# A change to a kernel

A Trainium2 kernel in Tile. Each change is traced through the code before it is run; then its result is given, and at the end why.

## The reference

~~~python
import numpy as np
import jax
import jax.numpy as jnp
def _softmax(x, axis=-1):
    return jax.nn.softmax(x, axis=axis)
def _gelu(x):
    return jax.nn.gelu(x, approximate=True)
def _silu(x):
    return jax.nn.silu(x)
def _sigmoid(x):
    return jax.nn.sigmoid(x)
def _layernorm(x, axis=-1, eps=1e-5):
    m = jnp.mean(x, axis=axis, keepdims=True)
    v = jnp.var(x, axis=axis, keepdims=True)
    return (x - m) / jnp.sqrt(v + eps)
def _scatter_add(tgt, idx, src, axis=0):
    return tgt.at[idx].add(src)
def _segment_sum(src, seg, n):
    return jax.ops.segment_sum(src, seg, n)
kernel_name = 'mk_conv_preact_d2_conv_nchw256_f8a961'
def setup_inputs(seed: int = 0):
    np.random.seed(seed)
    _w = jnp.asarray
    def _rec_inputs():
        import jax
        import jax.numpy as jnp
        _gk = jax.random.key(seed)
        x = -0.0002928 + 1 * jax.random.normal(jax.random.fold_in(_gk, 1), (4, 256, 64, 64), jnp.float32)
        return x
    x = _rec_inputs()
    def _L0_conv_setup():
        import jax, jax.numpy as jnp
        import numpy as np
        from jax import lax
        NUM_HEADS = 8
        HEAD_DIM = 32
        DIM = NUM_HEADS * HEAD_DIM
        SR = 2
        B, H, W = (4, 64, 64)
        key = jax.random.key(seed)
        ks = jax.random.split(key, 6)
        x = jax.random.normal(ks[0], (B, DIM, H, W), dtype=jnp.float32)
        Wq = jax.random.normal(ks[1], (DIM, DIM), dtype=jnp.float32) * (1.0 / np.sqrt(DIM))
        Wk = jax.random.normal(ks[2], (DIM, DIM, SR, SR), dtype=jnp.float32) * (1.0 / np.sqrt(DIM * SR * SR))
        Wv = jax.random.normal(ks[3], (DIM, DIM, SR, SR), dtype=jnp.float32) * (1.0 / np.sqrt(DIM * SR * SR))
        rel_h = jax.random.normal(ks[4], (1, NUM_HEADS, HEAD_DIM, 1, H // SR), dtype=jnp.float32)
        rel_w = jax.random.normal(ks[5], (1, NUM_HEADS, HEAD_DIM, W // SR, 1), dtype=jnp.float32)
        return {'x': x, 'Wq': Wq, 'Wk': Wk, 'Wv': Wv, 'rel_h': rel_h, 'rel_w': rel_w}
    _L0_conv_all = _L0_conv_setup()
    _L0_conv_in = {k: v for k, v in _L0_conv_all.items() if k in ('Wq', 'Wk', 'Wv', 'rel_h', 'rel_w', )}
    del _L0_conv_all
    def _L1_conv_setup():
        import jax, jax.numpy as jnp
        import numpy as np
        from jax import lax
        DIM = 256
        NUM_HEADS = 8
        AREA = 4
        HEAD_DIM = DIM // NUM_HEADS
        def _conv1x1(x, w, b):
            return jnp.einsum('bchw,oc->bohw', x, w) + b[None, :, None, None]
        def _dwconv7(x, w, b):
            y = lax.conv_general_dilated(x, w, window_strides=(1, 1), padding=[(3, 3), (3, 3)], dimension_numbers=('NCHW', 'OIHW', 'NCHW'), feature_group_count=x.shape[1])
            return y + b[None, :, None, None]
        key = jax.random.key(seed)
        ks = jax.random.split(key, 7)
        B, C, H, W = (4, DIM, 64, 64)
        x = jax.random.normal(ks[0], (B, C, H, W), dtype=jnp.float32)
        s = 0.02
        w_qkv = jax.random.normal(ks[1], (3 * C, C), dtype=jnp.float32) * s
        b_qkv = jnp.zeros((3 * C,), dtype=jnp.float32)
        w_pe = jax.random.normal(ks[2], (C, 1, 7, 7), dtype=jnp.float32) * s
        b_pe = jnp.zeros((C,), dtype=jnp.float32)
        w_proj = jax.random.normal(ks[3], (C, C), dtype=jnp.float32) * s
        b_proj = jnp.zeros((C,), dtype=jnp.float32)
        return {'x': x, 'w_qkv': w_qkv, 'b_qkv': b_qkv, 'w_pe': w_pe, 'b_pe': b_pe, 'w_proj': w_proj, 'b_proj': b_proj}
    _L1_conv_all = _L1_conv_setup()
    _L1_conv_in = {k: v for k, v in _L1_conv_all.items() if k in ('w_qkv', 'b_qkv', 'w_pe', 'b_pe', 'w_proj', 'b_proj', )}
    del _L1_conv_all
    return {
        "x": x,
        "L0_conv_Wq": _L0_conv_in["Wq"],
        "L0_conv_Wk": _L0_conv_in["Wk"],
        "L0_conv_Wv": _L0_conv_in["Wv"],
        "L0_conv_rel_h": _L0_conv_in["rel_h"],
        "L0_conv_rel_w": _L0_conv_in["rel_w"],
        "L1_conv_w_qkv": _L1_conv_in["w_qkv"],
        "L1_conv_b_qkv": _L1_conv_in["b_qkv"],
        "L1_conv_w_pe": _L1_conv_in["w_pe"],
        "L1_conv_b_pe": _L1_conv_in["b_pe"],
        "L1_conv_w_proj": _L1_conv_in["w_proj"],
        "L1_conv_b_proj": _L1_conv_in["b_proj"],
    }
def reference(x, L0_conv_Wq, L0_conv_Wk, L0_conv_Wv, L0_conv_rel_h, L0_conv_rel_w, L1_conv_w_qkv, L1_conv_b_qkv, L1_conv_w_pe, L1_conv_b_pe, L1_conv_w_proj, L1_conv_b_proj):
    import jax
    import jax.numpy as jnp
    def _L0_conv_ref(x, Wq, Wk, Wv, rel_h, rel_w):
        import jax, jax.numpy as jnp
        import numpy as np
        from jax import lax
        NUM_HEADS = 8
        HEAD_DIM = 32
        DIM = NUM_HEADS * HEAD_DIM
        SR = 2
        B, H, W = (4, 64, 64)
        b, c, h, w = x.shape
        nh, hd = (NUM_HEADS, HEAD_DIM)
        scale = hd ** (-0.5)
        dn = ('NCHW', 'OIHW', 'NCHW')
        q = jnp.einsum('oc,bchw->bohw', Wq, x).reshape(b, nh, hd, h * w)
        k = lax.conv_general_dilated(x, Wk, window_strides=(SR, SR), padding='VALID', dimension_numbers=dn).reshape(b, nh, hd, -1)
        v = lax.conv_general_dilated(x, Wv, window_strides=(SR, SR), padding='VALID', dimension_numbers=dn).reshape(b, nh, hd, -1)
        attn = jnp.einsum('bhdn,bhdm->bhnm', q, k)
        pos = (rel_h + rel_w).reshape(nh, hd, -1)
        attn = attn + jnp.einsum('bhdn,hdm->bhnm', q, pos)
        attn = jax.nn.softmax(attn * scale, axis=-1)
        out = jnp.einsum('bhdm,bhnm->bhdn', v, attn).reshape(b, c, h, w)
        return out
    def _L1_conv_ref(x, w_qkv, b_qkv, w_pe, b_pe, w_proj, b_proj):
        import jax, jax.numpy as jnp
        import numpy as np
        from jax import lax
        DIM = 256
        NUM_HEADS = 8
        AREA = 4
        HEAD_DIM = DIM // NUM_HEADS
        def _conv1x1(x, w, b):
            return jnp.einsum('bchw,oc->bohw', x, w) + b[None, :, None, None]
        def _dwconv7(x, w, b):
            y = lax.conv_general_dilated(x, w, window_strides=(1, 1), padding=[(3, 3), (3, 3)], dimension_numbers=('NCHW', 'OIHW', 'NCHW'), feature_group_count=x.shape[1])
            return y + b[None, :, None, None]
        B, C, H, W = x.shape
        N = H * W
        nh, hd, area = (NUM_HEADS, HEAD_DIM, AREA)
        Na = N // area
        Ba = B * area
        qkv = _conv1x1(x, w_qkv, b_qkv)
        qkv = qkv.reshape(B, 3 * C, N).transpose(0, 2, 1)
        qkv = qkv.reshape(Ba, Na, nh, 3, hd)
        q = qkv[:, :, :, 0, :]
        k = qkv[:, :, :, 1, :]
        v = qkv[:, :, :, 2, :]
        scale = jnp.asarray(hd, x.dtype) ** (-0.5)
        attn = jnp.einsum('bihd,bjhd->bhij', q, k) * scale
        attn = jax.nn.softmax(attn, axis=-1)
        out = jnp.einsum('bhij,bjhd->bihd', attn, v)
        out = out.reshape(B, N, C)
        v_full = v.reshape(B, N, C)
        out = out.reshape(B, H, W, C).transpose(0, 3, 1, 2)
        v_full = v_full.reshape(B, H, W, C).transpose(0, 3, 1, 2)
        out = out + _dwconv7(v_full, w_pe, b_pe)
        return _conv1x1(out, w_proj, b_proj)
    def _gn(v, G=32, eps=1e-5):
        B_, C_, H_, W_ = v.shape
        g = v.reshape(B_, G, C_ // G, H_, W_)
        m = jnp.mean(g, axis=(2, 3, 4), keepdims=True)
        s = jnp.var(g, axis=(2, 3, 4), keepdims=True)
        return ((g - m) / jnp.sqrt(s + eps)).reshape(v.shape)
    def _ln_c(v, eps=1e-6):
        m = jnp.mean(v, axis=1, keepdims=True)
        s = jnp.var(v, axis=1, keepdims=True)
        return (v - m) / jnp.sqrt(s + eps)
    def _ln_t(v, eps=1e-5):
        m = jnp.mean(v, axis=-1, keepdims=True)
        s = jnp.var(v, axis=-1, keepdims=True)
        return (v - m) / jnp.sqrt(s + eps)
    def _to_tokens(v):
        B_, C_, H_, W_ = v.shape
        return v.reshape(B_, C_, H_ * W_).transpose(0, 2, 1)
    def _from_tokens(t, like):
        B_, C_, H_, W_ = like.shape
        return t.transpose(0, 2, 1).reshape(B_, C_, H_, W_)
    x = x + _L0_conv_ref(_gn(x), L0_conv_Wq, L0_conv_Wk, L0_conv_Wv, L0_conv_rel_h, L0_conv_rel_w)
    x = x + _L1_conv_ref(_gn(x), L1_conv_w_qkv, L1_conv_b_qkv, L1_conv_w_pe, L1_conv_b_pe, L1_conv_w_proj, L1_conv_b_proj)
    return x
~~~

## The kernel

This version passes the check below. Parts that the changes do not touch are left out, as marked.

~~~python
from collections import deque
from contextlib import ExitStack
import concourse.bass as bass
import concourse.tile as tile
from concourse import mybir
from concourse.masks import make_identity
from concourse._compat import with_exitstack
FP = mybir.dt.float32
I32 = mybir.dt.int32
AF = mybir.ActivationFunctionType
ALU = mybir.AluOpType
AX = mybir.AxisListType
P = 128
B, C, HH, WW = 4, 256, 64, 64
N = HH * WW
CT = C // P
NH, HD = 8, 32
NAREA = 4
TA = N // NAREA
RA = HH // NAREA
MK = 1024
NKT = MK // P
CH = 512
NCH = N // CH
RC = CH // WW
HALO = 3
# ... lines 27 to 29 left out
XP = WW + 8
BAND = HH // 2 + 2 * HALO
BROWS = 42
# ... lines 33 to 58 left out
):
    nc = tc.nc
    V, S, G, T = nc.vector, nc.scalar, nc.gpsimd, nc.tensor
    const = ctx.enter_context(tc.tile_pool(name="const", bufs=1))
    pool = ctx.enter_context(tc.tile_pool(name="work", bufs=1))
    psum = ctx.enter_context(tc.tile_pool(name="psum", bufs=1, space=bass.MemoryType.PSUM))
    dram = ctx.enter_context(tc.tile_pool(name="dram", bufs=1, space=bass.MemoryType.DRAM))
    xv = x.rearrange("b (t p) n -> b p t n", p=P)
    ov = out.rearrange("b (t p) n -> b p t n", p=P)
    xmid = [[dram.tile([P, CT, CH], FP, name=f"xmid_{b}_{c}") for c in range(NCH)] for b in range(B)]
    attd = [[dram.tile([P, CT, CH], FP, name=f"attd_{b}_{c}") for c in range(NCH)] for b in range(B - 1)]
    vals = dram.tile([HH + 2 * HALO + BROWS - BAND, C, B, XP], FP, name="vals")
    conv = dram.tile([C, B, N], FP, name="conv")
    bands = dram.tile([C // TC, 9, BROWS + HH // 2 - 1, TC], FP, name="bands")
    def chunk_tile(name):
        return pool.tile([P, CT, CH], FP, tag="chunk", name=name, bufs=6)
# ... lines 75 to 81 left out
    wq0_sb = const.tile([P, CT, C], FP, name="wq0_sb")
    wk0_sb = const.tile([P, CT, 4, C], FP, name="wk0_sb")
    wv0_sb = const.tile([P, CT, 4, C], FP, name="wv0_sb")
    wqkv_sb = const.tile([P, CT, 3, C], FP, name="wqkv_sb")
    wp_sb = const.tile([P, CT, C], FP, name="wp_sb")
# ... lines 87 to 89 left out
    relh_sb = const.tile([P, CT, 32], FP, name="relh_sb")
    relw_sb = const.tile([P, CT, 32], FP, name="relw_sb")
    nc.sync.dma_start(relh_sb, relh.rearrange("(t p) j -> p t j", p=P))
    nc.sync.dma_start(relw_sb, relw.rearrange("(t p) j -> p t j", p=P))
    nc.sync.dma_start(wqkv_sb, wqkv.rearrange("(t p) k o -> p t k o", p=P))
    nc.sync.dma_start(wp_sb, wproj.rearrange("(t p) o -> p t o", p=P))
    bqkv_sb = const.tile([P, 3, CT], FP, name="bqkv_sb")
    nc.sync.dma_start(bqkv_sb, bqkv.rearrange("k (t p) -> p k t", p=P))
    bpe_sb = const.tile([P, CT], FP, name="bpe_sb")
    nc.sync.dma_start(bpe_sb, bpe.rearrange("(t p) -> p t", p=P))
    bproj_sb = const.tile([P, CT], FP, name="bproj_sb")
    nc.sync.dma_start(bproj_sb, bproj.rearrange("(t p) -> p t", p=P))
    bpv_sb = const.tile([P, CT], FP, name="bpv_sb")
    V.tensor_add(bpv_sb, bpe_sb, bqkv_sb[:, 2, :])
# ... lines 104 to 120 left out
    vouts = [const.tile([P, CT, RC, XP], FP, name=f"vout_{n}") for n in range(2)]
    for vout in vouts:
        G.memset(vout, 0.0)
    sums = const.tile([P, 2, len(BLOCKS) * UNITS], FP, name="sums")
    def product(out, lhsT, rhs, start, stop):
        for i in range(4):
            cols = slice(HD * i, HD * i + HD)
# ... lines 128 to 142 stand in the diff
            advance()
        return made[key]
    stats, norms = {}, {}
    def stats_of(key):
        if key not in stats:
            stats[key] = pool.tile([P, CT, NCH, 6], FP, tag="st", name=f"st_{key[0]}{key[1]}", bufs=2)
        return stats[key]
    def plan_norm(key, g, j):
        name = f"{key[0]}{key[1]}"
        made = {}
        def aggregate():
            for tag, cols in (("mv", 2), ("gmean", 1), ("dev", 1), ("gvar", 1)):
                shape = [P, CT, cols] if cols > 1 else [P, CT]
                made[tag] = pool.tile(shape, FP, tag=tag, name=f"{tag}_{name}", bufs=2)
            mv = made["mv"]
            for t in range(CT):
                V.bn_aggr(out=mv[:, t, :], in_=stats[key][:, t].rearrange("p c s -> p (c s)"))
        def means():
            mv, mean, dev = made["mv"], made["gmean"], made["dev"]
            ps = ps_pair(f"gm_{name}")[:, 0, :CT]
            T.matmul(ps, lhsT=gmat, rhs=mv[:, :, 0], start=True, stop=True)
            S.copy(mean, ps)
# ... lines 165 to 167 left out
        def variances():
            ps = ps_pair(f"gv_{name}")[:, 0, :CT]
            T.matmul(ps, lhsT=gmat, rhs=made["dev"], start=True, stop=True)
            S.activation(made["gvar"], ps, AF.Identity, bias=eps)
            norm = pool.tile([P, 2, CT], FP, tag="norm", name=f"norm_{name}", bufs=8)
            shift, rstd = norm[:, 0, :], norm[:, 1, :]
            G.tensor_tensor(rstd, made["gvar"], neghalf, ALU.pow)
            G.tensor_tensor(shift, made["gmean"], rstd, ALU.mult)
            G.tensor_scalar(shift, shift, -1.0, None, ALU.mult)
            norms[key] = shift, rstd
        at(g, j, aggregate)
        at(g, j + 1, means)
        at(g, j + 3, variances)
    def normalize(key, dst, src, t):
        shift, rstd = norms[key]
        S.activation(dst, src, AF.Identity, bias=shift[:, t : t + 1], scale=rstd[:, t : t + 1])
    qs, ks, vs, atts, dens, avs = {}, {}, {}, {}, {}, {}
    def k_tile(key):
        return pool.tile([P, 2, MK], FP, tag="k", name="k_" + "_".join(map(str, key)), bufs=2)
    def v_tile(key):
        return pool.tile([P, NKT, C], FP, tag="v", name="v_" + "_".join(map(str, key)), bufs=2)
    def scores(unit, j):
        q, k = unit[1](), unit[2]()
        p = [pool.tile([P, 2, CH], FP, tag="p", name="p", bufs=10) for _ in range(2)]
        pairs = [ps_pair("s"), ps_pair("s")]
        for h in range(4):
            rows = slice(HD * h, HD * h + HD)
            T.matmul(
                pairs[h // 2][:, h % 2, :], lhsT=k[rows, unit[0], j * P : (j + 1) * P], rhs=q[rows, :],
                start=True, stop=True,
            )
        for i in range(2):
            S.activation(p[i], pairs[i], AF.Exp, scale=SCALE)
        return p
    def weighted(unit, j, p, av):
        v = unit[3]()
        for h in range(4):
            T.matmul(
                av[HD * h : HD * h + HD, :], lhsT=v[:, j, unit[0] * P + HD * h : unit[0] * P + HD * h + HD],
# ... lines 207 to 213 stand in the diff
            )
    def divide(g, unit):
        den_sb = pool.tile([P, CH], FP, tag="den", name="den_sb", bufs=1)
        few = pool.tile([P, 2, CH // HD], FP, tag="few", name="few", bufs=2)
        rows = dram.tile([4, CH], FP, tag="rows", name=f"rows_{g}", bufs=4)
        S.copy(den_sb, dens.pop(g))
        if g == len(units) - 1:
            rb = pool.tile([P, CH], FP, tag="p", name="rb", bufs=10)
            V.reciprocal(rb, den_sb)
            V.tensor_mul(unit[4]()[:, unit[0], :], avs.pop(g), rb)
            V.tensor_reduce(sums[:, 0, g : g + 1], den_sb, AX.X, ALU.add)
            V.tensor_reduce(sums[:, 1, g : g + 1], rb, AX.X, ALU.add)
            return
        nc.sync.dma_start(rows, den_sb[0:P:HD, :])
        nc.sync.dma_start(few[:, 0, :], rows.rearrange("h (q n) -> (h q) n", n=CH // HD))
        made = {}
        def reciprocals():
            rb = made["rb"] = pool.tile([P, CH], FP, tag="rb", name="rb", bufs=1)
            recs = dram.tile([4, CH], FP, tag="recs", name=f"recs_{g}", bufs=4)
            V.reciprocal(few[:, 1, :], few[:, 0, :])
            V.tensor_reduce(sums[:, :, g], few, AX.X, ALU.add)
            nc.sync.dma_start(recs.rearrange("h (q n) -> (h q) n", n=CH // HD), few[:, 1, :])
            for h in range(4):
                nc.sync.dma_start(rb[HD * h : HD * h + HD, :], recs[h : h + 1, :].to_broadcast([HD, CH]))
        def multiply():
            V.tensor_mul(unit[4]()[:, unit[0], :], avs.pop(g), made["rb"])
        at(g + 1, 5, reciprocals)
        at(g + 2, 1, multiply)
    def att_of(key):
        if key not in atts:
            atts[key] = pool.tile([P, CT, CH], FP, tag="att", name="att_" + "_".join(map(str, key)), bufs=1)
        return atts[key]
    def plan_a(b, u, prep):
        key = ("A", b)
# ... lines 248 to 251 left out
        def add_stats(c):
            for t in range(CT):
                V.bn_stats(out=stats_of(key)[:, t, c, :], in_=seen[c][:, t, :])
        taps = {}
        def load(a):
            areas[a] = [first[2 * a + half] if b == 0 else load_chunk(b, 2 * a + half, "xa") for half in range(2)]
        def make_taps(a):
            h = pool.tile([P, CT, TA], FP, tag="h", name=f"taps_{b}_{a}", bufs=3)
            taps[a] = h.rearrange("p t (u w n) -> p t u w n", u=2, w=2)
            for half, part in enumerate(areas.pop(a)):
                pixels = part.rearrange("p t (i u j w) -> p t u w i j", u=2, w=2, j=32)
                for t in range(CT):
                    for i in range(2):
                        normalize(
                            key,
# ... lines 267 to 338 stand in the diff
            V.tensor_add(xcs[c], xcs[c], atts["A", b, c])
        def store_chunk(c):
            xc = xcs.pop(c)
            for t in range(CT):
                V.bn_stats(out=stats_of(("B", b))[:, t, c, :], in_=xc[:, t, :])
            nc.sync.dma_start(xmid[b][c], xc)
        for c in range(NCH):
# ... lines 346 to 352 stand in the diff
        return [
            (
                n % 2,
                lambda n=n: need(qs, ("A", b, n // 2))[:, n % 2, :],
                lambda: need(ks, key),
                lambda: need(vs, key),
                lambda n=n: att_of(("A", b, n // 2)),
# ... lines 360 to 362 left out
    def plan_b(b, u):
        key = ("B", b)
        hs = {}
        def load(a):
            hs[a] = pool.tile([P, CT, TA], FP, tag="h", name=f"h1_{b}_{a}", bufs=3)
            for half in range(2):
                nc.sync.dma_start(hs[a][:, :, half * CH : (half + 1) * CH], xmid[b][2 * a + half])
        def norm(a):
# ... lines 371 to 435 stand in the diff
            cv = chunk_tile(f"cv_{b}_{c}")
            nc.sync.dma_start(cv, conv[:, b, c * CH : (c + 1) * CH].rearrange("(t p) n -> p t n", p=P))
            att = None
            if b < B - 1:
                att = chunk_tile(f"at_{b}_{c}")
                nc.sync.dma_start(att, attd[b][c])
            rest[c] = cv, att
        def add_conv(c):
            cv, att = rest[c]
            if att is None:
# ... lines 446 to 470 stand in the diff
                at(g, j + 1, lambda c=c: store_att(c))
# ... lines 472 to 483 stand in the diff
                lambda n=n: need(qs, ("B", b, n // 2))[:, n % 2, :],
                lambda n=n: need(ks, ("B", b, n // 4)),
                lambda n=n: need(vs, ("B", b, n // 4)),
                lambda n=n: att_of(("B", b, n // 2)),
            )
            for n in range(UNITS)
        ]
    def plan_zeros(g):
        def zeros():
            zero = pool.tile([P, 8 * B * XP], FP, tag="rows", name="zero", bufs=2)
            V.memset(zero, 0.0)
            for lo, hi in ((0, 3), (67, 71), (71, 74)):
                nc.sync.dma_start(
                    vals[lo:hi].rearrange("r c b x -> (r c b x)").rearrange("(p n) -> p n", n=8 * B * XP),
                    zero[: (hi - lo) * C // 8],
# ... lines 499 to 501 left out
        def taps():
            tap = pool.tile([NTAP, C], FP, tag="cout", name="tap", bufs=2)
            nc.sync.dma_start(tap, wpe.rearrange("c k -> k c"))
            for n in range(7):
                nc.sync.dma_start(
                    bands[:, :7, BAND - 1 - n, :].rearrange("k x c -> x k c"),
                    tap[7 * n : 7 * n + 7, :].rearrange("x (k c) -> x k c", c=TC),
                )
        at(g, 0, zeros)
        at(g, 2, taps)
    def plan_values(b, c, start):
        made = {}
        def load():
            made["h"] = chunk_tile(f"hv_{b}_{c}")
            nc.sync.dma_start(made["h"], xmid[b][c])
# ... lines 517 to 546 stand in the diff
        def load():
            row, size = C * B * XP, 4 * B * XP
            made["x"] = xs = pool.tile([3 * BROWS, 2, 4, B, XP], FP, tag="rows", name=f"rows_{n}", bufs=2)
            for half in range(2):
                for s in range(3):
                    nc.sync.dma_start(
                        xs[s * BROWS : (s + 1) * BROWS, half].rearrange("p c b x -> p (c b x)")[:, : size - s],
                        bass.AP(
                            tensor=vals.tensor, offset=vals.offset + (1 - half) * (HH // 2) * row + n * size + s,
                            ap=[[row, BROWS], [1, size - s]],
                        ),
                    )
            k, part = divmod(4 * n, TC)
            if part == 0:
                band = band_tiles[k] = pool.tile([3 * BROWS, 3, HH // 2, TC], FP, tag="band", name=f"band_{k}", bufs=2)
                step = (BROWS + HH // 2 - 1) * TC
                for s in range(3):
                    nc.sync.dma_start(
                        band[s * BROWS : (s + 1) * BROWS].rearrange("p g y c -> p g (y c)"),
                        bass.AP(
                            tensor=bands.tensor, offset=bands.offset + (9 * k + s) * step,
                            ap=[[TC, BROWS], [3 * step, 3], [1, HH // 2 * TC]],
                        ),
# ... lines 570 to 576 stand in the diff
                        c = 2 * (m // 2) + i
                        T.matmul(
# ... lines 579 to 586 stand in the diff
                nc.sync.dma_start(
                    conv[4 * n + 2 * ch : 4 * n + 2 * ch + 2].rearrange("i b (y x) -> y (i b) x", x=WW),
                    out[HH * ch : HH * (ch + 1)],
# ... lines 590 to 596 stand in the diff
    ends = {}
    for i, (layer, b) in enumerate(BLOCKS):
        u = i * UNITS
        if layer == "A":
            units += plan_a(b, u, u - UNITS)
            ends[b] = u + UNITS
            plan_norm(("B", b), u + UNITS + 1, 7)
# ... lines 604 to 606 left out
    for b in range(B):
        for c in range(NCH):
            plan_values(b, c, ends[b] + 2.0 + (0.4 if b == B - 1 else 1.5) * c)
    for n in range(C // 4):
        plan_conv(n, begin + pace * n)
    later, now = {}, [0]
    def soon(steps, f):
# ... lines 614 to 622 stand in the diff
            advance()
    engines = mybir.EngineType
    ctx.enter_context(
        tc.manual_schedule(engines={engines.PE, engines.Activation, engines.DVE, engines.Pool, engines.SP})
    )
    def sum_up(g, j, ps):
        for i in range(2):
            if j:
                soon(1, lambda i=i: V.tensor_add(ps[0][i], ps[0][i], ps[j][i]))
        if j == NKT - 1:
            soon(2, lambda: divisors(g, ps[0]))
            soon(2, lambda: divide(g, units[g]))
    before = None
    last = len(units) * NKT
    while now[0] < last or plan or later or side:
        g, j = divmod(now[0], NKT)
        if now[0] < last:
            if j == 0:
# ... lines 641 to 655 stand in the diff
                av = psum.tile([P, CH], FP, tag="av", name="av", bufs=1)
            sum_up(g, j, ps)
            before = units[g], j, ps[j], av
        for f in later.pop(now[0], []):
            f()
# ... lines 661 to 665 left out
    ps = ps_pair("count")[0:1, 0, 0:1]
    T.matmul(ps, lhsT=least, rhs=ones[:, 0:1], start=True, stop=True)
    V.tensor_scalar(bad, ps, -1.0, float(P), ALU.mult, ALU.add)
class PairUnit:
    def __init__(self, group, qd, s):
        self.group, self.qd, self.s = group, qd, s
# ... lines 672 to 688 left out
):
    nc = tc.nc
    V, S, G, T = nc.vector, nc.scalar, nc.gpsimd, nc.tensor
    const = ctx.enter_context(tc.tile_pool(name="gconst", bufs=1))
    pool = ctx.enter_context(tc.tile_pool(name="gwork", bufs=1))
    psum = ctx.enter_context(tc.tile_pool(name="gpsum", bufs=1, space=bass.MemoryType.PSUM))
    xv = x.rearrange("b (t p) n -> b p t n", p=P)
    ov = out.rearrange("b (t p) n -> b p t n", p=P)
# ... lines 697 to 703 left out
    wq0_sb = const.tile([P, CT, C], FP, name="wq0_sb")
    wk0_sb = const.tile([P, CT, 4, C], FP, name="wk0_sb")
    wv0_sb = const.tile([P, CT, 4, C], FP, name="wv0_sb")
    wqkv_sb = const.tile([P, CT, 3, C], FP, name="wqkv_sb")
    wp_sb = const.tile([P, CT, C], FP, name="wp_sb")
# ... lines 709 to 711 left out
    relh_sb = const.tile([P, CT, 32], FP, name="relh_sb")
    relw_sb = const.tile([P, CT, 32], FP, name="relw_sb")
# ... lines 714 to 719 left out
    bqkv_sb = const.tile([P, 3, CT], FP, name="bqkv_sb")
# ... lines 721 to 723 left out
    bproj_sb = const.tile([P, CT], FP, name="bproj_sb")
# ... lines 725 to 744 left out
    def ps_small(name):
        return psum.tile([P, CH], FP, tag="m", name=name, bufs=1)
    def ps_wide(name):
        return psum.tile([P, 2, CH], FP, tag="s", name=name, bufs=3)
# ... lines 749 to 795 left out
        for kt in tiles:
# ... lines 797 to 801 left out
        for kt in range(NKT):
# ... lines 803 to 806 left out
    def spread_heads(tiles, cols, ps, bias):
        for i in range(4):
            dst = tiles[i % 2][64 * (i // 2) : 64 * (i // 2) + 32, cols]
            rows = slice(32 * i, 32 * i + 32)
# ... lines 811 to 816 left out
    def project_heads(tiles, cols, w, h, hcols, bias, name, wide=False):
        ps = ps_any(name, wide)
# ... lines 819 to 822 left out
        qt, half = n // 2, n % 2
# ... lines 824 to 836 left out
        V.tensor_reduce(u.nm, u.mx, AX.X, ALU.max, negate=True)
    def max_rows(u):
        ps = ps_small("nm_rows")
# ... lines 840 to 847 left out
    def probs(u, kt):
        s = ps_wide("s_exp")
        for i in range(2):
            rows = slice(64 * i, 64 * i + 33)
# ... lines 852 to 856 left out
        S.activation(p, s, AF.Exp, scale=SCALE)
# ... lines 858 to 911 left out
    def layer0(b, xs):
# ... lines 913 to 917 left out
        ks = [k_tiles(f"k0_{qd}") for qd in range(2)]
        v = v_tile(f"v0")
        for a in range(NAREA):
            h = pool.tile([P, CT, RP * WW], FP, tag="h", name=f"h_0kv_{a}", bufs=2)
            taps = h[:, :, :TA].rearrange("p t (u w n) -> p t u w n", u=2, w=2)
# ... lines 923 to 929 left out
            for qd in range(2):
# ... lines 931 to 940 left out
                for i in range(4):
                    rows = slice(32 * i, 32 * i + 32)
# ... lines 943 to 957 left out
        hs, qs, atts = {}, {}, {}
        def make_h(a):
            hs[a] = normed(xs, mean, rstd, a * RA, (a + 1) * RA, f"0_{a}")
        def make_q(g, wide=False):
            c, qd = g // 2, g % 2
            qs[g] = pair_tiles("q", CH, 4, f"q0_{g}")
            project_heads(
                qs[g], slice(0, CH), wq0_sb[:, :, qd * P : (qd + 1) * P], hs[c // 2],
                slice((c % 2) * CH, (c % 2 + 1) * CH), None, f"q0ps_{g}", wide,
            )
# ... lines 968 to 975 left out
        def finish(c):
            add_stats(st1, xs[c // 2], c // 2, c % 2)
# ... lines 978 to 981 left out
        side = {u: [] for u in range(2 * ngroups)}
# ... lines 983 to 995 left out
    def layer1(b, xs, st):
        mean, rstd = group_stats(st, f"1")
        hs, qs, ks, vs, atts, pads, accs = {}, {}, {}, {}, {}, {}, {}
# ... lines 999 to 1005 left out
        def make_q(g, wide=False):
            a, half, qd = g // 4, g // 2 % 2, g % 2
            qs[g] = pair_tiles("q", CH, 4, f"q1_{g}")
            project_heads(
                qs[g], slice(0, CH), wqkv_sb[:, :, 0, qd * P : (qd + 1) * P], hs[a],
                own(a, half * CH, CH), bqkv_sb[:, 0, qd : qd + 1], f"q1ps_{g}", wide,
            )
        def make_k(a, qd, half, wide=False):
            if half == 0:
                ks[a, qd] = k_tiles(f"k1_{a}_{qd}")
            project_heads(
                ks[a, qd], slice(half * CH, (half + 1) * CH), wqkv_sb[:, :, 1, qd * P : (qd + 1) * P],
                hs[a], own(a, half * CH, CH), bqkv_sb[:, 1, qd : qd + 1],
                f"k1ps_{a}_{qd}_{half}", wide,
            )
        def make_v(a, m, wide=False):
            if m == 0:
                vs[a] = v_tile(f"v1_{a}")
            ps = ps_any(f"v1ps_{a}_{m}", wide)
            for n in range(2):
                for t in range(CT):
                    T.matmul(
                        ps[:, n * C : (n + 1) * C], lhsT=hs[a][:, t, own(a, (2 * m + n) * P, P)],
                        rhs=wqkv_sb[:, t, 2, :], start=(t == 0), stop=(t == CT - 1),
                    )
            for n in range(2):
                V.tensor_add(
                    vs[a][:, 2 * m + n, :, 0::2, :], by_head_pairs(ps[:, n * C : (n + 1) * C]),
                    by_head_pairs(bv_bc),
                )
# ... lines 1036 to 1076 left out
        def finish(a, half):
            cols = slice(half * CH, (half + 1) * CH)
            for t in range(CT):
                acc = accs[a, t][:, cols]
                G.tensor_tensor(acc, acc, atts[2 * a + half][:, t, :], ALU.add)
            o = att_tile(f"o_{a}_{half}")
            for to in range(CT):
                ps = ps_small(f"ops_{a}_{half}_{to}")
                for t in range(CT):
                    T.matmul(
                        ps, lhsT=wp_sb[:, t, to * P : (to + 1) * P], rhs=accs[a, t][:, cols],
                        start=(t == 0), stop=(t == CT - 1),
                    )
                V.scalar_tensor_tensor(
                    o[:, to, :], ps, bproj_sb[:, to : to + 1], xs[a][:, to, cols], ALU.add, ALU.add
                )
            nc.sync.dma_start(
                ov[bass.ds(b, 1)].rearrange("o p t n -> p (o t) n")[:, :, a * TA + half * CH : a * TA + (half + 1) * CH], o
            )
# ... lines 1096 to 1102 left out
        side = {u: [] for u in range(2 * ngroups)}
# ... lines 1104 to 1124 left out
        for half in range(2):
# ... lines 1126 to 1130 left out
        for half in range(2):
# ... lines 1132 to 1135 left out
def two_attention_layers(tc: tile.TileContext, *args: bass.AP):
    nc = tc.nc
    with tc.tile_pool(name="verdict", bufs=1) as pool:
# ... lines 1139 to 1148 left out
):
# ... lines 1150 to 1168 left out
    args = [
        nc.dram_tensor(f"in_{k}", v.shape, mybir.dt.from_np(v.dtype), kind="ExternalInput").ap()
# ... lines 1171 to 1177 left out
~~~

## The check

Each version is built for the chip and then run in the instruction-level simulator with its race detector on. The run must end, and the outputs must be finite and agree with the reference within bounds. A version can fail by a data race, a semaphore race, a deadlock, NaN or inf, wrong values, a read of memory that it has not written, or a refusal by the build. The simulator fills memory that was never written with NaN and refuses most reads of bytes that still belong to an earlier tile. Tile gives a tile its slot at its first write; tiles of one tag take their slots in the order in which the code first writes them, while other ready work may be reordered; a deadlock over slots is found when the kernel is built.

## Change 1, to the kernel above

~~~diff
--- before.py
+++ after.py
@@ -128,15 +128,21 @@
             T.matmul(out[cols, :], lhsT=lhsT[:, cols], rhs=rhs, start=start, stop=stop)
     def ps_pair(name):
         return psum.tile([P, 2, CH], FP, tag="s", name=name, bufs=3)
+    def ps_side(name):
+        return psum.tile([P, CH], FP, tag="side", name=name, bufs=1)
     plan = {}
     def at(g, j, f):
         g, j = g + int(j // NKT), int(j % NKT)
         plan.setdefault((g, j), []).append(f)
     side = deque()
+    def task(parts, f, *args):
+        side.append([parts, f(*args)])
     def advance():
+        side[0][0] -= 1
         try:
-            next(side[0])
+            next(side[0][1])
         except StopIteration:
+            assert side[0][0] == 0
             side.popleft()
     def need(made, key):
         while key not in made:
@@ -207,7 +213,7 @@
                 rhs=p[h // 2][:, h % 2, :], start=(j == 0), stop=(j == NKT - 1),
             )
     def divisors(g, p):
-        dens[g] = psum.tile([P, CH], FP, tag="den", name="den", bufs=1)
+        dens[g] = ps_pair("den")[:, 0, :]
         for h in range(4):
             T.matmul(
                 dens[g][HD * h : HD * h + HD, :], lhsT=ones, rhs=p[h // 2][:, h % 2, :], start=True, stop=True,
@@ -267,72 +273,71 @@
                             taps[a][:, t, i, :, P * half : P * half + P].rearrange("p w (i j) -> p w i j", j=32),
                             pixels[:, t, i], t,
                         )
-        def make_k(a):
-            if a == 0:
+        def make_k(a, qd):
+            if "k" not in taps:
                 taps["k"] = k_tile(key)
-            k, ps = taps["k"], ps_pair(f"k0ps_{b}_{a}")
-            for qd in range(2):
-                for n in range(8):
-                    t, i, w = n // 4, n // 2 % 2, n % 2
-                    product(
-                        ps[:, qd, :256], lhsT=wk0_sb[:, t, 2 * i + w, qd * P : (qd + 1) * P],
-                        rhs=taps[a][:, t, i, w], start=(n == 0), stop=(n == 7),
-                    )
-                    if n == 3 or n == 7 and qd == 0:
-                        yield
-            S.copy(k[:, :, a * 256 : (a + 1) * 256], ps[:, :, :256])
+            k, ps = taps["k"], ps_side(f"k0ps_{b}_{a}_{qd}")[:, :256]
+            for n in range(8):
+                t, i, w = n // 4, n // 2 % 2, n % 2
+                product(
+                    ps, lhsT=wk0_sb[:, t, 2 * i + w, qd * P : (qd + 1) * P], rhs=taps[a][:, t, i, w],
+                    start=(n == 0), stop=(n == 7),
+                )
+                if n % 2 and n < 7:
+                    yield
+            S.copy(k[:, qd, a * 256 : (a + 1) * 256], ps)
             if a == NAREA - 1:
-                for qd in range(2):
-                    rows = k[:, qd, :].rearrange("p (i j) -> p i j", j=32)
-                    V.tensor_add(rows, rows, relh_sb[:, qd : qd + 1, :].to_broadcast([P, 32, 32]))
-                    V.tensor_add(rows, rows, relw_sb[:, qd, :].unsqueeze(2).to_broadcast([P, 32, 32]))
-                ks[key] = k
-        def make_v(a):
-            if a == 0:
+                rows = k[:, qd, :].rearrange("p (i j) -> p i j", j=32)
+                V.tensor_add(rows, rows, relh_sb[:, qd : qd + 1, :].to_broadcast([P, 32, 32]))
+                V.tensor_add(rows, rows, relw_sb[:, qd, :].unsqueeze(2).to_broadcast([P, 32, 32]))
+                if qd == 1:
+                    ks[key] = k
+        def make_v(a, m):
+            if "v" not in taps:
                 taps["v"] = v_tile(key)
-            v, ps = taps["v"], ps_pair(f"v0ps_{b}_{a}")
-            for m in range(2):
-                for n in range(8):
-                    t, i, w = n // 4, n // 2 % 2, n % 2
-                    product(
-                        ps[:, m, :C], lhsT=taps[a][:, t, i, w, m * P : (m + 1) * P],
-                        rhs=wv0_sb[:, t, 2 * i + w, :], start=(n == 0), stop=(n == 7),
-                    )
-                    if n == 3 or n == 7 and m == 0:
-                        yield
-            S.copy(v[:, 2 * a : 2 * a + 2, :], ps[:, :, :C])
-            if a == NAREA - 1:
+            v, ps = taps["v"], ps_side(f"v0ps_{b}_{a}_{m}")[:, :C]
+            for n in range(8):
+                t, i, w = n // 4, n // 2 % 2, n % 2
+                product(
+                    ps, lhsT=taps[a][:, t, i, w, m * P : (m + 1) * P], rhs=wv0_sb[:, t, 2 * i + w, :],
+                    start=(n == 0), stop=(n == 7),
+                )
+                if n % 2 and n < 7:
+                    yield
+            S.copy(v[:, 2 * a + m, :], ps)
+            if a == NAREA - 1 and m == 1:
                 vs[key] = v
         for c in range(NCH):
             at(prep + c // 2, 4 * (c % 2), lambda c=c: look(c))
             at(prep + c // 2, 4 * (c % 2) + 3, lambda c=c: add_stats(c))
         plan_norm(key, prep + 4, 1)
         for a in range(NAREA):
-            g = u - NAREA + a
-            at(g - 1, 2, lambda a=a: load(a))
-            at(g - 1, 5, lambda a=a: make_taps(a))
-            at(g, 0, lambda a=a: make_k(a))
-            at(g, 3, lambda a=a: make_v(a))
-        xcs, hqs = {}, {}
+            g = prep + 6 + 2.3 * a
+            at(0, int(NKT * (g - 0.8)), lambda a=a: load(a))
+            at(0, int(NKT * (g - 0.3)), lambda a=a: make_taps(a))
+            for n in range(2):
+                at(0, int(NKT * (g + 0.6 * n)), lambda a=a, n=n: task(4, make_k, a, n))
+                at(0, int(NKT * (g + 0.6 * n + 1.2)), lambda a=a, n=n: task(4, make_v, a, n))
+        xcs, hqs, made_q = {}, {}, {}
         def fetch(c):
             hqs[c] = load_chunk(b, c, "hq")
         def norm_chunk(c):
             for t in range(CT):
                 normalize(key, hqs[c][:, t, :], hqs[c][:, t, :], t)
-        def make_q(c):
-            hq = hqs.pop(c)
-            q = pool.tile([P, 2, CH], FP, tag="q", name=f"q0_{b}_{c}", bufs=2)
-            ps = ps_pair(f"q0ps_{b}_{c}")
-            for qd in range(2):
-                for t in range(CT):
-                    product(
-                        ps[:, qd, :], lhsT=wq0_sb[:, t, qd * P : (qd + 1) * P], rhs=hq[:, t, :],
-                        start=(t == 0), stop=(t == CT - 1),
-                    )
-                if qd == 0:
+        def make_q(c, qd):
+            if qd == 0:
+                made_q[c] = pool.tile([P, 2, CH], FP, tag="q", name=f"q0_{b}_{c}", bufs=2)
+            hq, ps = hqs[c], ps_side(f"q0ps_{b}_{c}_{qd}")
+            for t in range(CT):
+                product(
+                    ps, lhsT=wq0_sb[:, t, qd * P : (qd + 1) * P], rhs=hq[:, t, :], start=(t == 0), stop=(t == CT - 1)
+                )
+                if t == 0:
                     yield
-            S.copy(q, ps)
-            qs["A", b, c] = q
+            S.copy(made_q[c][:, qd, :], ps)
+            if qd == 1:
+                qs["A", b, c] = made_q.pop(c)
+                hqs.pop(c)
         def load_residual(c):
             xcs[c] = load_chunk(b, c, "xc")
         def add_residual(c):
@@ -346,7 +351,8 @@
             g = u + 2 * c
             at(g - 2, 4, lambda c=c: fetch(c))
             at(g - 1, 1, lambda c=c: norm_chunk(c))
-            at(g - 1, 4, lambda c=c: make_q(c))
+            for qd in range(2):
+                at(g - 1, 4, lambda c=c, qd=qd: task(2, make_q, c, qd))
             at(g + 2, 4, lambda c=c: load_residual(c))
             at(g + 3, 4, lambda c=c: add_residual(c))
             at(g + 3, 5, lambda c=c: store_chunk(c))
@@ -371,65 +377,64 @@
             for t in range(CT):
                 normalize(key, hs[a][:, t, :], hs[a][:, t, :], t)
         kvs = {}
-        def make_k(a, qd):
-            if qd == 0:
+        def make_k(a, qd, half):
+            if qd == 0 and half == 0:
                 kvs["k"] = k_tile(("B", b, a))
-            k, ps = kvs["k"], ps_pair(f"k1ps_{b}_{a}_{qd}")
-            for half in range(2):
-                for t in range(CT):
-                    product(
-                        ps[:, half, :], lhsT=wqkv_sb[:, t, 1, qd * P : (qd + 1) * P],
-                        rhs=hs[a][:, t, half * CH : (half + 1) * CH], start=(t == 0), stop=(t == CT - 1),
-                    )
-                if half == 0:
+            k, ps = kvs["k"], ps_side(f"k1ps_{b}_{a}_{qd}_{half}")
+            for t in range(CT):
+                product(
+                    ps, lhsT=wqkv_sb[:, t, 1, qd * P : (qd + 1) * P],
+                    rhs=hs[a][:, t, half * CH : (half + 1) * CH], start=(t == 0), stop=(t == CT - 1),
+                )
+                if t == 0:
                     yield
             S.activation(
-                k[:, qd, :].rearrange("p (h n) -> p h n", h=2), ps, AF.Identity, bias=bqkv_sb[:, 1, qd : qd + 1]
-            )
-            if qd == 1:
+                k[:, qd, half * CH : (half + 1) * CH], ps, AF.Identity, bias=bqkv_sb[:, 1, qd : qd + 1]
+            )
+            if qd == 1 and half == 1:
                 ks["B", b, a] = k
-        def make_v(a, half):
-            if half == 0:
+        def make_v(a, n):
+            if n == 0:
                 kvs["v"] = v_tile(("B", b, a))
-            v, ps = kvs["v"], ps_pair(f"v1ps_{b}_{a}_{half}").rearrange("p k (m c) -> p (k m) c", m=2)
-            for m in range(4):
-                kt = 4 * half + m
+            v, ps = kvs["v"], ps_side(f"v1ps_{b}_{a}_{n}").rearrange("p (m c) -> p m c", m=2)
+            for m in range(2):
+                kt = 2 * n + m
                 for t in range(CT):
                     product(
                         ps[:, m, :], lhsT=hs[a][:, t, kt * P : (kt + 1) * P],
                         rhs=wqkv_sb[:, t, 2, :], start=(t == 0), stop=(t == CT - 1),
                     )
-                if m == 1:
+                if m == 0:
                     yield
-            S.copy(v[:, 4 * half : 4 * half + 4, :], ps)
-            if half == 1:
+            S.copy(v[:, 2 * n : 2 * n + 2, :], ps)
+            if n == 3:
                 vs["B", b, a] = v
-        def make_q(c):
-            q = pool.tile([P, 2, CH], FP, tag="q", name=f"q1_{b}_{c}", bufs=2)
-            ps = ps_pair(f"q1ps_{b}_{c}")
-            for qd in range(2):
-                for t in range(CT):
-                    product(
-                        ps[:, qd, :], lhsT=wqkv_sb[:, t, 0, qd * P : (qd + 1) * P],
-                        rhs=hs[c // 2][:, t, (c % 2) * CH : (c % 2 + 1) * CH],
-                        start=(t == 0), stop=(t == CT - 1),
-                    )
-                if qd == 0:
+        def make_q(c, qd):
+            if qd == 0:
+                kvs["q"] = pool.tile([P, 2, CH], FP, tag="q", name=f"q1_{b}_{c}", bufs=2)
+            q, ps = kvs["q"], ps_side(f"q1ps_{b}_{c}_{qd}")
+            for t in range(CT):
+                product(
+                    ps, lhsT=wqkv_sb[:, t, 0, qd * P : (qd + 1) * P],
+                    rhs=hs[c // 2][:, t, (c % 2) * CH : (c % 2 + 1) * CH],
+                    start=(t == 0), stop=(t == CT - 1),
+                )
+                if t == 0:
                     yield
-            for qd in range(2):
-                S.activation(q[:, qd, :], ps[:, qd, :], AF.Identity, bias=bqkv_sb[:, 0, qd : qd + 1])
-            qs["B", b, c] = q
+            S.activation(q[:, qd, :], ps, AF.Identity, bias=bqkv_sb[:, 0, qd : qd + 1])
+            if qd == 1:
+                qs["B", b, c] = q
         for a in range(NAREA):
             g = u + 4 * a
             at(g - 6, 3, lambda a=a: load(a))
             at(g - 5, 2, lambda a=a: norm(a))
+            for n in range(4):
+                at(g - 4, 1 + 4 * n, lambda a=a, n=n: task(2, make_k, a, n // 2, n % 2))
+                at(g - 2, 1 + 3 * n, lambda a=a, n=n: task(2, make_v, a, n))
+        for c in range(NCH):
             for qd in range(2):
-                at(g - 4, 1 + 4 * qd, lambda a=a, qd=qd: make_k(a, qd))
-            for half in range(2):
-                at(g - 2 - half, 1, lambda a=a, half=half: make_v(a, 1 - half))
-        for c in range(NCH):
-            at(u + 2 * c - 1, 4, lambda c=c: make_q(c))
-        rest = {}
+                at(u + 2 * c - 1, 3, lambda c=c, qd=qd: task(2, make_q, c, qd))
+        rest, made_x = {}, {}
         def store_att(c):
             nc.sync.dma_start(attd[b][c], atts.pop(("B", b, c)))
         def load_rest(c):
@@ -446,25 +451,22 @@
                 att = atts["B", b, c]
             for t in range(CT):
                 V.scalar_tensor_tensor(cv[:, t, :], cv[:, t, :], bpv_sb[:, t : t + 1], att[:, t, :], ALU.add, ALU.add)
-        def project(c):
-            cv = rest.pop(c)[0]
-            ps = ps_pair(f"ops_{b}_{c}")
-            for to in range(CT):
-                for t in range(CT):
-                    product(
-                        ps[:, to, :], lhsT=wp_sb[:, t, to * P : (to + 1) * P], rhs=cv[:, t, :],
-                        start=(t == 0), stop=(t == CT - 1),
-                    )
-                if to == 0:
-                    xm = chunk_tile(f"xm_{b}_{c}")
-                    nc.sync.dma_start(xm, xmid[b][c])
+        def project(c, to):
+            cv, ps = rest[c][0], ps_side(f"ops_{b}_{c}_{to}")
+            if to == 0:
+                made_x[c] = chunk_tile(f"xm_{b}_{c}")
+                nc.sync.dma_start(made_x[c], xmid[b][c])
+            for t in range(CT):
+                product(
+                    ps, lhsT=wp_sb[:, t, to * P : (to + 1) * P], rhs=cv[:, t, :], start=(t == 0), stop=(t == CT - 1)
+                )
+                if t == 0:
                     yield
-            for to in range(CT):
-                S.activation(cv[:, to, :], ps[:, to, :], AF.Identity, bias=bproj_sb[:, to : to + 1])
-            soon(1, lambda: finish(c, cv, xm))
-        def finish(c, cv, xm):
-            V.tensor_add(xm, xm, cv)
-            nc.sync.dma_start(ov[b][:, :, c * CH : (c + 1) * CH], xm)
+            xm = made_x[c]
+            V.scalar_tensor_tensor(xm[:, to, :], ps, bproj_sb[:, to : to + 1], xm[:, to, :], ALU.add, ALU.add)
+            if to == 1:
+                rest.pop(c)
+                nc.sync.dma_start(ov[b][:, :, c * CH : (c + 1) * CH], made_x.pop(c))
         for c in range(NCH):
             g, j = u + 2 * c + 3, 2
             if b < B - 1:
@@ -472,12 +474,14 @@
                 g, j = 0, int(NKT * (late + spread * (b * NCH + c)))
             else:
                 at(g, j, lambda c=c: add_conv(c))
-                at(g, j, lambda c=c: project(c))
+                for to in range(CT):
+                    at(g, j, lambda c=c, to=to: task(2, project, c, to))
                 g, j = g - 1, 4
             at(g, j, lambda c=c: load_rest(c))
             if b < B - 1:
                 at(g, j + 4, lambda c=c: add_conv(c))
-                at(g, j + 5, lambda c=c: project(c))
+                for to in range(CT):
+                    at(g, j + 5, lambda c=c, to=to: task(2, project, c, to))
         return [
             (
                 n % 2,
@@ -517,30 +521,30 @@
         def norm():
             for t in range(CT):
                 normalize(("B", b), made["h"][:, t, :], made["h"][:, t, :], t)
-        def values():
-            h, vout = made.pop("h"), vouts[c % 2]
-            ps = ps_pair(f"vals_ps_{b}_{c}")
-            for t in range(CT):
-                for tt in range(CT):
-                    product(
-                        ps[:, t, :], lhsT=wqkv_sb[:, tt, 2, t * P : (t + 1) * P], rhs=h[:, tt, :],
-                        start=(tt == 0), stop=(tt == CT - 1),
+        def values(t):
+            h, vout = made["h"], vouts[c % 2]
+            ps = ps_side(f"vals_ps_{b}_{c}_{t}")
+            for tt in range(CT):
+                product(
+                    ps, lhsT=wqkv_sb[:, tt, 2, t * P : (t + 1) * P], rhs=h[:, tt, :],
+                    start=(tt == 0), stop=(tt == CT - 1),
+                )
+                if tt == 0:
+                    yield
+            S.activation(
+                vout[:, t, :, HALO : HALO + WW], ps.rearrange("p (r w) -> p r w", w=WW), AF.Identity,
+                bias=bqkv_sb[:, 2, t : t + 1],
+            )
+            if t == CT - 1:
+                for r in range(RC):
+                    nc.sync.dma_start(
+                        vals[HALO + HH - 1 - c * RC - r, :, b, :].rearrange("(t p) x -> p t x", p=P), vout[:, :, r, :]
                     )
-                if t == 0:
-                    yield
-            for t in range(CT):
-                S.activation(
-                    vout[:, t, :, HALO : HALO + WW], ps[:, t, :].rearrange("p (r w) -> p r w", w=WW), AF.Identity,
-                    bias=bqkv_sb[:, 2, t : t + 1],
-                )
-            for r in range(RC):
-                nc.sync.dma_start(
-                    vals[HALO + HH - 1 - c * RC - r, :, b, :].rearrange("(t p) x -> p t x", p=P), vout[:, :, r, :]
-                )
         when = int(start * NKT)
         at(0, when, load)
         at(0, when + 5, norm)
-        at(0, when + 7, values)
+        for t in range(CT):
+            at(0, when + 7, lambda t=t: task(2, values, t))
     band_tiles = {}
     def plan_conv(n, start):
         made = {}
@@ -570,7 +574,7 @@
                     )
         def convolve():
             xs, (k, part) = made.pop("x"), divmod(4 * n, TC)
-            ps = ps_pair(f"conv_ps_{n}")[:, 0, :].rearrange("p (i b x) -> p i b x", i=2, b=B)
+            ps = ps_side(f"conv_ps_{n}").rearrange("p (i b x) -> p i b x", i=2, b=B)
             for i in range(2):
                 for g in range(3):
                     for m in range(4):
@@ -579,8 +583,8 @@
                             ps[HD * m : HD * m + HD, i], lhsT=band_tiles[k][:, g, :, part + c],
                             rhs=xs[:, m % 2, c, :, 3 * g : 3 * g + WW], start=(g == 0), stop=(g == 2),
                         )
-                if i == 0:
-                    yield
+                    if (i, g) in ((0, 1), (1, 0)):
+                        yield
             out = pool.tile([P, 2 * B, WW], FP, tag="cout", name=f"cout_{n}", bufs=2)
             S.copy(out, ps.rearrange("p i b x -> p (i b) x"))
             for ch in range(2):
@@ -590,7 +594,7 @@
                 )
         when = int(start * NKT)
         at(0, when, load)
-        at(0, when + 4, convolve)
+        at(0, when + 4, lambda: task(3, convolve))
     begin, pace = 70.5, 0.6
     late, spread = begin + pace * (C // 4) + 1.5, 0.6
     units = []
@@ -614,9 +618,7 @@
         later.setdefault(now[0] + steps, []).append(f)
     def do(g, j):
         for f in plan.pop((g, j), []):
-            task = f()
-            if task is not None:
-                side.append(task)
+            f()
     for g, j in sorted(k for k in plan if k[0] < 0):
         do(g, j)
         while side:
@@ -641,15 +643,14 @@
                 ps = {}
             ps[j] = scores(units[g], j)
         do(g, j)
-        rooms = (0, 2, 3, 4, 5, 6, 7) if begin < g < late else (0, 2, 4, 5, 7)
-        for _ in range((j in rooms or len(side) > 2) + (len(side) > 4)):
-            if side:
-                advance()
         if before is not None:
             weighted(*before)
             if j == 0:
                 avs[g - 1] = pool.tile([P, CH], FP, tag="av", name="av_sb", bufs=2)
                 S.copy(avs[g - 1], before[3])
+        waiting = sum(n for n, _ in side)
+        for _ in range(min(waiting, 1 + (waiting > 12) + (waiting > 24) - (j == 1))):
+            advance()
         before = None
         if now[0] < last:
             if j == 0:
~~~

### Trace

1. Hunks in order.
- `ps_side`: tag "side", [P,512] fp32, one bank, bufs=1. `task` queues `[parts, generator]`; `advance` asserts the count.
- `divisors`: `den` moves to bank 0 of a tag "s" pair.
- A `make_k`, `make_v`, `make_q`: one `ps_side` tile per half; prep times become `prep + 6 + 2.3*a`.
- B `make_k`, `make_v`, `make_q`: split the same way, new times.
- `project(c, to)`: VectorE adds `ps`, bias and `xm`; `finish` is removed.
- `values(t)`: the stores to `vals` come in the last part of t=1.
- `convolve`: `ps_side`, two yields.
- `do` drops return values. The main loop advances `1 + (waiting>12) + (waiting>24) - (j==1)` parts after `weighted`.

2. PSUM. Tag "s" 3×2 banks, "av" 1, "side" 1, "den" gone: 8 of 8 banks, which fits.

3. Part counts against `assert side[0][0] == 0`. A k/v yield at n=1,3,5, so 4 parts, `task(4`. q, B k/v, `project` and `values` yield once, `task(2`. `convolve` yields at (0,1),(1,0), `task(3`. All match.

4. Can the single "side" slot or `den` block? `advance` runs only `side[0]`, so each task's evacuation is traced before the next task's first matmul. `divisors` is followed directly by `divide`, whose `S.copy(den_sb, dens.pop(g))` frees the pair. No cycle forms there.

5. Accumulation across yields. In B `make_v`, m=0 finishes both t before m=1's `start`. The Trainium skill, "PSUM — Partial Sum Buffer", states that such a start clears bits over the bank and quadrants, not data, so m=0's sums survive. No other matmul writes the side bank in between. The new `scalar_tensor_tensor` in `project` has one PSUM tensor input, `ps`, with `xm` and the bias in SBUF: legal.

6. Block order. `BLOCKS` and `UNITS` stand in lines left out. The printed constants fix them: `n // 2` over 8 chunks gives 16 units. `begin = 70.5` must follow the last `plan_values` start, `ends[3] + 2 + 2.8`, and `late + 0.6*23 = 124.2` lies inside 128 units. That gives A0 to A3 first, `ends[3] = 64`, B0 at u=64. Step number is 8g+j.

7. A prep and rings. Variances land at (prep+4,4); the first `make_taps` is at prep+5.7. The last `make_v` is queued at prep+14.7, before u=prep+16. `k_tile` for the next block is first written at prep+6, when the tile two back is finished. Tag "h" holds at most two taps tiles at 2.3 spacing. B k for area a starts at (g-4,1), after area a-2's last scores in unit g-5. These close on bufs=2 and bufs=3.

8. Who writes `vals` before the conv `load`? `need` guards only `qs`, `ks`, `vs`; the conv `load` runs directly from `do` at `int(70.5*8) = 564`. Queue arrivals:
- `values` b=3, 4 parts each, at when+7: 535, 538, 541, 544, 547, 551, 554, 557.
- B0 v (a=1), 2 parts: 529, 532, 535, 538.
- B0 q, 4 parts: 539, 555.
- B0 k (a=2), 2 parts: 545, 549, 553, 557.
- B0 v (a=2): 561, 564.

Within a step, B's tasks precede `values`, since `plan_b` is planned first.

9. Backlog left after each step. It is empty at 534. 535:5, 536:4, 537:4, 538:9, 539:11, 540:10, 541:12, 542:11, 543:10. At 544 `need(qs)` drains through q, leaving 4. 544:7, 545:9, 546:8, 547:11, 548:10, 549:11, 550:10, 551:12, 552:11, 553:12, 554:14, 555:16, 556:14, 557:18, 558:16, 559:14.

At 560 `need` drains through the q of 555 and leaves k(557) with 2 parts and `values` c=7 with 4. Step 560 runs one k part. Step 561 has j=1 and waiting 7, so none. Step 562 ends k. Step 563 runs the first part of `values(0)`. At 564 `do(g, j)` comes before the advance, with three parts of c=7 outstanding; its stores are traced at 566.

10. What the load at 564 reads. Chunk c=7 writes `vals[HALO + HH - 1 - 56 - r]`, rows 10 down to 3, for b=3. `zeros` covers rows 0–2 and 67–73 only. The load with half=1 has offset `0*row + 0 + s`, 42 rows, size 4·B·XP: rows 0–41, channels 0–3, all four b. Rows 3–10 of b=3 have no earlier writer. Dependencies follow the traced order, so the later stores wait behind this read. `vals` is a tile with no earlier owner, so those bytes hold the NaN fill. `convolve(0)` contracts over those rows, NaN enters `conv[0:4, 3]`, and `project` for b=3 mixes it across output channels. Load n=1 at 568 comes after the stores.

11. Tag "chunk", bufs=6. During b=3's values the live `hv` tiles peak at five (0–4 at 540, 2–6 at 547, 3–7 at 550), with no other chunk user.

In the late phase, loads fall at 883, 888, 892, 897, 902, 907, 912, 916 and `project` five steps later. At 916 the live set is cv4, xm4, cv5, cv6, cv7, at7, and B3's first `cv` is a seventh. cv4's last reader is the TensorE product of the same step, which needs nothing from that load, so a slot frees. Steps 917 to 941 stay at or below six. The steps after 941 repeat this load pattern and were not counted out, so a slot deadlock there remains possible. `look` and `load_chunk` are in lines left out.

12. `conv` against `load_rest`. The last `convolve` is queued at 870, ahead of the q of 875, which `need` drains at 880; the first late load is at 883, so all of `conv` is stored.

13. Weighing. Banks, asserts, operands and the k/v/q/h rings close. The fault of steps 8 to 10 is fixed by trace order and holds on every schedule, given the block order derived in step 6. A chunk-slot deadlock would be met earlier, at build, but the counted steps do not produce one. The read of unwritten `vals` rows should pass as NaN fill rather than be refused, so the forecast is NaN in the conv result and in the output for batch 3.

Verdict before the run: it produces NaN or inf (chance of passing: 8 in 100).

### Result

The version produced NaN or inf.

~~~text
NonfiniteError: vals_126 has 2304 nan elements, 4.761904761904762%
~~~

## Trying a fix

Steps 8 to 10 found this fault. The message's 2304 NaN elements are 8 rows × 4 channels × 72 columns of chunk c=7, b=3. Its 4.76% gives 48384, the 42 × 1152 elements of the `half=1`, `s=0` read in `load` for n=0 at step 564.

~~~diff
--- before.py
+++ after.py
@@ -541,4 +541,5 @@
                         vals[HALO + HH - 1 - c * RC - r, :, b, :].rearrange("(t p) x -> p t x", p=P), vout[:, :, r, :]
                     )
+                value_rows[b, c] = True
         when = int(start * NKT)
         at(0, when, load)
@@ -546,8 +547,11 @@
         for t in range(CT):
             at(0, when + 7, lambda t=t: task(2, values, t))
-    band_tiles = {}
+    band_tiles, value_rows = {}, {}
     def plan_conv(n, start):
         made = {}
         def load():
+            for b in range(B):
+                for c in range(NCH):
+                    need(value_rows, (b, c))
             row, size = C * B * XP, 4 * B * XP
             made["x"] = xs = pool.tile([3 * BROWS, 2, 4, B, XP], FP, tag="rows", name=f"rows_{n}", bufs=2)
~~~

`need` now drains the three outstanding parts of c=7 before `load` at 564 is traced, so the stores to `vals` precede every read of it. All `values` tasks are queued by 557, so the drain cannot meet an empty `side`. No tile or bank is added, and each "side" tile is still evacuated before the next. The small shift in order leaves a low risk of a slot deadlock, and wrong values may have been hidden by the NaN. Chance of passing: 88 in 100.

The patched version passed the check.

The pass confirms that tracing the missing stores ahead of `load` was enough; the patched version was not run on a chip. The patch cures the fault and keeps the split tasks, `ps_side` and the new pacing. It gives up the spacing of the `values` parts drained at step 564. Waiting once for the last key would do as well, since `side` is first in, first out; a later `begin` could also bring the load after the stores.

## Why change 1 failed

Tile orders a read only after the writes traced before it. Before the change `values` was one two-part task per chunk in the same queue, and that kernel's pass shows the stores were traced in time; no line enforced it, because `load` runs straight from `do`.

A chip would be harmed as well: by the code, the load is ordered ahead of the stores and would feed stale HBM bytes to the convolution (not run).

The trace in hindsight. Steps 8 to 10 decided it, and the run bears them out. Step 10's "NaN enters `conv[0:4, 3]`" describes a path the run did not reach; the check stopped on `vals_126` itself. Step 13's forecast of NaN in the conv result and in the output for batch 3 was not reached for the same reason. Step 6 rested on the left-out `BLOCKS` and `UNITS`, and step 9 took the queue as empty at 534; the message agrees with the outcome of both. Step 11 miscounts step 916: `project(4, ...)` is queued at 907 ahead of the q of chunk 1 of b=3, which `need` drains at 912, so cv4 and xm4 are already done. The live set is cv5, xm5, cv6, cv7, at7 and B3's first `cv`, six tiles and not seven. Step 11's doubt is settled: the kernel built, so tag "chunk" does not deadlock. The patched version passed, so no second fault was hidden.

To carry over. When a change lengthens or re-paces the deferred task queue that holds a producer's DMA stores while the reader stays on a fixed step, count the backlog up to that step, or find the line that drains the queue before the read is traced.
